# A change to a kernel

A Trainium2 kernel in raw Bass. Each change is traced through the code before it is run; then its result is given, and at the end why.

## The inputs

From the reference program:

~~~python
kernel_name = 'mk_gnn_resnorm_d4_gnn_r32_d0b686'
~~~

The reference program's inputs, by name, type and shape:

~~~text
x: float32 [3125, 256]
src: int32 [50000]
dst: int32 [50000]
edge_attr_3: float32 [50000, 3]
edge_weight: float32 [50000]
L0_gnn_weight: float32 [512, 256]
L0_gnn_bias: float32 [256]
L1_gnn_W: float32 [256, 256]
L1_gnn_a_src: float32 [8, 32]
L1_gnn_a_dst: float32 [8, 32]
L1_gnn_edge_W: float32 [256, 3]
L1_gnn_edge_b: float32 [256]
L1_gnn_bias: float32 [256]
L2_gnn_W_gcn: float32 [256, 64]
L2_gnn_b_gcn: float32 [64]
L2_gnn_g0: float32 [64]
L2_gnn_beta0: float32 [64]
L2_gnn_W1: float32 [64, 256]
L2_gnn_a_src1: float32 [4, 64]
L2_gnn_a_dst1: float32 [4, 64]
L2_gnn_b1: float32 [256]
L2_gnn_g1: float32 [256]
L2_gnn_beta1: float32 [256]
L2_gnn_W2: float32 [256, 256]
L2_gnn_a_src2: float32 [4, 64]
L2_gnn_a_dst2: float32 [4, 64]
L2_gnn_b2: float32 [256]
L2_gnn_g2: float32 [256]
L2_gnn_beta2: float32 [256]
L3_gnn_l0_w1: float32 [256, 256]
L3_gnn_l0_b1: float32 [256]
L3_gnn_l0_g1: float32 [256]
L3_gnn_l0_be1: float32 [256]
L3_gnn_l0_w2: float32 [256, 256]
L3_gnn_l0_b2: float32 [256]
L3_gnn_l0_g2: float32 [256]
L3_gnn_l0_be2: float32 [256]
L3_gnn_l1_w1: float32 [256, 256]
L3_gnn_l1_b1: float32 [256]
L3_gnn_l1_g1: float32 [256]
L3_gnn_l1_be1: float32 [256]
L3_gnn_l1_w2: float32 [256, 256]
L3_gnn_l1_b2: float32 [256]
L3_gnn_l1_g2: float32 [256]
L3_gnn_l1_be2: float32 [256]
L3_gnn_l2_w1: float32 [256, 256]
L3_gnn_l2_b1: float32 [256]
L3_gnn_l2_g1: float32 [256]
L3_gnn_l2_be1: float32 [256]
L3_gnn_l2_w2: float32 [256, 256]
L3_gnn_l2_b2: float32 [256]
~~~

## The kernel

This version passes the check below. Parts that the changes do not touch are left out, as marked.

~~~python
from contextlib import ExitStack
import concourse.bass as bass
from concourse import mybir
P = 128
N = 3125
NT = 25
NP = NT * P
E = 50000
ET = 392
EB, EQ = 4, 98
S = ET + NT - 1
SB, SQ = 4, 104
UN, HU = 16, 8
AU = 32
# ... lines 15 to 18 left out
CARRY = NC * CW - ET + 1
# ... lines 20 to 22 left out
HOLD, GRP = 8, 5
# ... lines 24 to 29 left out
GW = 272
# ... lines 31 to 38 left out
QU = 4
AK = 2 * 32 + 3 * 4
# ... lines 41 to 49 left out
AX = mybir.AxisListType
# ... lines 51 to 55 left out
def build(nc, a):
    with ExitStack() as ctx:
        def sb(name, shape, dt=F32):
            return ctx.enter_context(nc.sbuf_tensor(name, shape, dt))
        def sem(name):
            return ctx.enter_context(nc.semaphore(name))
        def dram(name, shape, dt=F32):
            return nc.dram_tensor(name, shape, dt).ap()
        shared_sb = sb("shared_sb", [P, UN * GW + 2 * NP])
# ... lines 65 to 72 left out
        alpha = score_sb[:, NT * GW:NT * GW + S * 8].rearrange("p (s h) -> p s h", s=S)
# ... lines 74 to 92 left out
        iota_p = sb("iota_p", [P, 1])
        iota_m = sb("iota_m", [P, 1])
        ident = sb("ident", [P, P])
        before = sb("before", [P, P])
        ones = sb("ones", [P, P])
# ... lines 98 to 116 left out
        flat_s = shared_sb[:, 0:UN * GW]
        flat_o = onehot[:, :, :].rearrange("p u w -> p (u w)")
        attr_c = flat_s[0:AK, 0:QU * P].bitcast(BF16).rearrange("p (h k e) -> p h k e", h=2, k=QU)
        lo_hot = flat_s[:, 512:512 + UN * NT].rearrange("p (u t) -> p u t", u=UN)
        MIX1, MIX2 = NT + D // 8 + 1, NT + 3
        mixed1 = shared_sb[:, 6656:6656 + 2 * QU * 8 * MIX1].rearrange("p (r u h w) -> p r u h w", r=2, u=QU, h=8)
# ... lines 123 to 129 stand in the diff
        flat_h = score_sb[:, 0:NT * GW]
        wide = flat_a[:, 16 * GW:16 * GW + UN * P].bitcast(BF16).rearrange("p (q n e) -> p q n e", q=UN // QU, n=2)
        src_b = flat_a[:, 0:152].bitcast(BF16)[:, 0:3 * 4 * NT].rearrange("p (m h t) -> p m h t", m=3, h=4)
# ... lines 133 to 154 left out
        hot_t0 = flat_o[:, 0:1024].rearrange("p (h e) -> p h e", h=2)
# ... lines 156 to 179 left out
        ring = {"gcn": shared_sb[:, 0:HOLD * GRP * CW // 2].bitcast(BF16).rearrange("p (r c w) -> p r c w", r=HOLD, c=GRP),
# ... lines 181 to 196 left out
        ps = ctx.enter_context(nc.psum_tensor("ps", [P, 8, 512], F32))
        table = [dram(f"table{k}", (NP, D)) for k in range(3)]
        t_adj = dram("t_adj", (ACELLS, 1), BF16)
        t_key = dram("t_key", (S, P))
# ... lines 201 to 212 stand in the diff
        step_mm = sem("step_mm")
        step_acc = sem("step_acc")
        w_ready = sem("w_ready")
        dv = sem("dv")
        moved = [sem(f"moved{k}") for k in range(NACC)]
        attr_in = [sem(f"attr_in{h}") for h in range(2)]
        key_in = [sem(f"key_in{h}") for h in range(2)]
        adj_in = [sem(f"adj_in{r}") for r in range(HOLD)]
        adj_used = sem("adj_used")
        def runs(end, *names):
            return [(n + end, c) for n, c in names]
        def by_layer(name, *counts):
            return [(f"{name}{k}", c) for k, c in enumerate(counts)]
        turns = [(n, NT) for n in ("x2", "gcnt", "gatt1", "gatt2", "l2r", "x3", "gint0", "gint1")]
        dense = ("gcn", "gin0", "gin1", "gin2")
        parts = [(f"{c}{n}", 1 if c else (5 if n == "gcn" else NT)) for n in dense for c in ("", "c")]
        products = [(n, NT) for n in ("gcn", "gat1", "gat2", "gin_last")]
        gin = [(n, 2 * len(NODE_CHUNKS)) for n in ("gin_mm1_0", "gin_mm2_0", "gin_mm1_1", "gin_mm2_1", "gin_mm1_2")]
        norms = [(n, 1) for n in ("gcn", "gat1", "gat2", "gin0a", "gin0b", "gin1a", "gin1b", "gin2a")]
        rooted = [("ln0", NG)] + [(n, 1) for n in ("deg", "ln1", "bn_gcn", "bn_gat1", "bn_gat2", "ln2", "bn_gin0a", "bn_gin0b",
                                   "bn_gin1a", "bn_gin1b", "bn_gin2a", "ln3")]
        shared = [runs("_tp", *turns), runs("_ev", *turns), runs("_mm", *products), runs("_ev", *products),
                  gin, runs("_ev", *gin), [("var_" + n, c) for n, c in rooted], [("std_" + n, c) for n, c in rooted],
                  [("bnsc_" + n, c) for n, c in norms],
                  by_layer("al_t", 8, 4, 4), by_layer("scan_f", 8, 4, 4), by_layer("scan_r", 8, 4, 4), by_layer("peak_t", 8, 4, 4),
                  by_layer("peak_ev", 8, 4, 4), by_layer("ends", 2, 2, 2), by_layer("carried", 2, 2, 2), by_layer("carry_t", 2, 2, 2),
                  by_layer("segs_done", 1, 1, 1), by_layer("lrelu", 1, 1, 1), by_layer("alpha_sub", 1, 1, 1), by_layer("exp", 1, 1, 1),
                  by_layer("scores", 1, 1, 1), by_layer("ln", NG, 1, 1, 1), by_layer("gin_z", 1, 1, 1), by_layer("gin_h", 1, 1),
                  [(f"elu_neg{k}", 2) for k in (1, 2)], [(f"elu_exp{k}", 2) for k in (1, 2)],
                  [(f"{n}{k}", 1) for k in (1, 2) for n in ("gat_in", "self_sub", "gat_out")] + [("elu2", 1)],
                  [("self_w1", 1), ("self_w2", 1)],
# ... lines 244 to 249 stand in the diff
            base, signal = 0, sem("s_" + group[0][0])
            for name, n in group:
                stage[name] = (signal, base)
                base += n
        def done(name):
            if name not in stage:
                stage[name] = (sem("s_" + name), 0)
            return stage[name][0]
        def count(name, n):
            return done(name), stage[name][1] + n
        block = ctx.enter_context(nc.Block())
        IDX = {n: i for i, n in enumerate(ROWS)}
        COL = {n: i for i, n in enumerate(COLS)}
# ... lines 263 to 273 left out
        turn_at = {k: n for n, k in enumerate(turn_order)}
        product_at = {k: n for n, k in enumerate(product_order)}
# ... lines 276 to 287 left out
        def _(sp):
# ... lines 289 to 297 left out
            first = NP - CARRY
# ... lines 299 to 323 left out
            def on_each(t, first, n):
                return t[bass.ds(first, n), :].rearrange("s e -> (s e)").unsqueeze(0).to_broadcast([P, n * P])
            sp.wait_ge(*count("key_out", 32))
            with sp.Fori(0, L0IT) as i:
                for q in range(L0N):
                    k, h = L0N * i + q, q % 2
                    sp.wait_ge(*count("key_used", k + 1))
                    sp.sem_inc(done("sp_go"), 1)
                    sp.dma_start(wide_key[:, h, :], on_each(t_key, i * L0U + q * L0H, L0H)).then_inc(key_in[h], 16)
                    sp.wait_ge(*count("l0_hot", k + 1))
                    sp.wait_ge(*count("l0_eq", k + 1))
                    sp.sem_inc(done("sp_go"), 1)
                    sp.dma_start(wide0[:, h, :], on_each(t_drel, i * L0U + q * L0H, L0H)).then_inc(wide0_in[h], 16)
                    sp.dma_start(wide_src[:, h, :], on_each(t_src, i * L0U + q * L0H, L0H)).then_inc(src_in[h], 16)
# ... lines 338 to 340 left out
            for g in range(NG):
# ... lines 342 to 346 left out
                for k in range(NACC):
                    into = flat_a[:, g * GRP * D:(g + 1) * GRP * D] if k == 0 else group_in[g][:, k - 1, :]
                    put(into.rearrange("p (t d) -> p t d", t=GRP), t_neigh[k][g * GRP * P:(g + 1) * GRP * P, :].rearrange("(t p) d -> p t d", p=P),
# ... lines 350 to 372 stand in the diff
                    at = lap * NC * GRP + j
                    if at >= HOLD:
                        sp.wait_ge(adj_used, at - HOLD + 1)
# ... lines 376 to 383 left out
            ring_in("gcn", 0, 0, NC * GRP)
            score_rows(1)
            sp.wait_ge(*count("gcn_mm", NT))
            put(weights[:, 2:4, 0:D], a["L2_gnn_W2"].rearrange("(c p) n -> p c n", p=P), done("ld_gat2"))
            score_rows(2)
            for l in range(3):
# ... lines 390 to 396 left out
                put(weights[:, 0:2, 0:D], a[f"L3_gnn_l{l}_w1"].rearrange("(c p) n -> p c n", p=P), done(f"ld_gin{l}"))
                put(weights[:, 2:4, 0:D], a[f"L3_gnn_l{l}_w2"].rearrange("(c p) n -> p c n", p=P), done(f"ld_gin{l}"))
# ... lines 399 to 405 left out
        def _(pool):
# ... lines 407 to 410 left out
            pool.iota(iota_p[:, :], [[0, 1]], 0, 1, allow_small_or_imprecise_dtypes=True).then_inc(done("iota"), 1)
            pool.memset(ones[:, :], 1.0).then_inc(done("iota"), 1)
            pool.wait_ge(*count("te", 1))
            for b in range(SB):
                at = bass.IndirectOffsetOnAxis(ap=te_i[:, b:b + 1], axis=0)
                pool.indirect_dma_start(key_i[:, b, :], None, a["dst2"], at).then_inc(done("key_rows"), 16)
                pool.indirect_dma_start(srow_i[:, b, :], None, a["src2"], at).then_inc(done("src_rows"), 16)
# ... lines 418 to 424 stand in the diff
                for u in range(L0H):
                    if not first:
                        pool.wait_ge(moved[u], 16 * k)
                    pool.sem_inc(done("l0_prev" if u == L0H - 1 else "pool_go"), 1)
                    pool.indirect_dma_start(t_neigh[u], bass.IndirectOffsetOnAxis(ap=idx_b[:, q * L0H + u:q * L0H + u + 1], axis=0),
                                            msg[:, q * L0H + u, :], None, compute_op=ALU.add).then_inc(moved[u], 16)
            pool.sem_inc(done("l0_prev"), 3)
            pool.wait_ge(*count("zero_tab", 16 * NACC * (NT + 1)))
            l0_scatter(0, 0, first=True)
            with pool.Fori(0, L0IT - 1) as i:
                for q in range(1, L0N + 1):
                    l0_scatter(L0N * i + q, q % L0N)
            for q in range(1, L0N):
                l0_scatter(L0N * (L0IT - 1) + q, q)
# ... lines 439 to 452 stand in the diff
                pool.wait_ge(*count("dst_mm", 3))
                pool.sem_inc(done("pool_go"), 1)
                for j in range(EDGES_T):
                    if j >= NACC:
                        pool.wait_ge(moved[j % NACC], 16 * (L0K + j // NACC))
                    pool.indirect_dma_start(t_adj, bass.IndirectOffsetOnAxis(ap=adj_x[:, j:j + 1], axis=0), counts[:, j:j + 1],
                                            None).then_inc(moved[j % NACC], 16)
            def carry_ends(name, ready):
                pool.wait_ge(*ready)
                for i, n in enumerate(SEQ):
                    if i >= 2:
                        pool.wait_ge(*count("agg_mm_" + name, i - 1))
                    pool.sem_inc(done("pool_go"), 1)
                    for k in range(CT):
                        last = pool.tensor_scalar(ends_at[:, i % 2, k, :], iota[:, :], carry_d[:, n, k:k + 1], None, ALU.is_equal)
# ... lines 468 to 473 stand in the diff
                        pool.wait_ge(idx_ready, (S // HU) * g + 4 * i + h + 1)
                        pool.sem_inc(done("pool_go"), 1)
                        for c in (2 * h, 2 * h + 1):
# ... lines 477 to 482 left out
                            pool.sem_inc(done("pool_go"), 1)
                            for u in range(c * GU, c * GU + GU):
                                pool.indirect_dma_start(slots[:, u, 0:w], None, tab, bass.IndirectOffsetOnAxis(ap=idx_a[:, u:u + 1], axis=0)
                                                        ).then_inc(gath[c] if c < NACC else moved[c - NACC], 16)
            adjacency()
# ... lines 488 to 494 stand in the diff
        @block.tensor
        def _(pe):
            pe.sem_inc(step_mm, AU)
            pe.sem_inc(done("l0_pre"), 2)
            pe.sem_inc(done("enc_free"), 2)
            pe.sem_inc(done("src_mm"), 2)
            pe.sem_inc(done("dst_mm"), 2)
            pe.sem_inc(done("l0_x"), 2)
            tn_regs = [pe.alloc_register(f"pe_tn{u}") for u in range(UN)]
            def tiles_of(first, n):
                pe.load(tn_regs[0:n], tn_i[0:1, bass.ds(first, n)])
# ... lines 506 to 516 left out
            for b in range(EB):
                mm = pe.matmul(ps[:, 0, 0:S], ones[0:EQ, :], mask_t[:, b, :], start=(b == 0), stop=(b == EB - 1))
            for o in range(SB):
                for b in range(EB):
                    mm = pe.matmul(ps[0:SQ, 1, o:o + 1], mask_t[:, b, o * SQ:(o + 1) * SQ], ones[0:EQ, 0:1],
# ... lines 522 to 578 left out
            def first_layer_nodes():
# ... lines 580 to 585 left out
                for g in range(NG + 2):
                    if g < NG:
                        now = range(GRP * g, GRP * g + GRP)
# ... lines 589 to 594 left out
                    if g >= 2:
                        now = range(GRP * (g - 2), GRP * (g - 2) + GRP)
# ... lines 597 to 600 left out
                        for t in now:
# ... lines 602 to 609 left out
            def node_rows(name, chunks, p, w, wait, n):
                pe.wait_ge(*count(wait, n))
                for t in range(NT):
                    if t >= 4:
                        pe.wait_ge(*count(name + "_ev", t - 3))
                    for j, c in enumerate(chunks):
# ... lines 616 to 619 left out
            def look_up(k, H):
                pe.wait_ge(*count(f"scores{k}", 1))
                ahead = 2 if k == 0 else 1
                with pe.Fori(0, S // UN) as i:
                    at = tiles_of(i * UN, UN)
                    for q in range(UN // QU):
                        n = 4 * (S // UN) * k + 4 * i + q
                        if k == 0:
                            pe.wait_ge(attr_in[q % 2], 48 * (2 * i + q // 2 + 1))
                            pe.wait_ge(*count("enc_done", 4 * i + q + 2))
                            for j in range(QU):
# ... lines 631 to 637 stand in the diff
                            if k == 0:
# ... lines 639 to 651 stand in the diff
                                mm = pe.matmul(ps[:, 2 + q % 2, 24 * j:24 * j + 24], hot, dst_b[:, bass.ds(at[q * QU + j], 1), :, :],
                                               start=True, stop=True)
                        mm.then_inc(done("dst_mm"), 1)
                pe.wait_ge(*count("dst_used", 4 * (S // UN) * (k + 1) + 2))
            def max_segments(k, H):
                pe.wait_ge(*count(f"lrelu{k}", 1))
                for h in range(H):
                    if h >= 4:
                        pe.wait_ge(*count(f"scan_f{k}", h - 3))
                    for b in range(SB):
                        mm = pe.transpose(ps[0:SQ, h % 4, b * P:(b + 1) * P], alpha[:, b * SQ:(b + 1) * SQ, h], ident[:, :])
# ... lines 663 to 680 left out
            def add_up(g, w):
                with pe.Fori(0, S // AU) as i:
# ... lines 683 to 791 left out
            for l in range(3):
# ... lines 793 to 800 left out
                pe.wait_ge(*count(f"ld_gin{l}", 32))
                def gin_mm(name, w0, src):
                    n = 0
                    for n0, w in NODE_CHUNKS:
                        for m in range(DC):
                            if n >= 4:
                                pe.wait_ge(*count(name + "_ev", n - 3))
                            for c in range(DC):
                                mm = pe.matmul(ps[:, 4 + n % 4, 0:w], weights[:, w0 + c, m * P:(m + 1) * P], src[:, c, n0:n0 + w],
# ... lines 810 to 818 left out
                else:
                    node_rows("gin_last", (2, 3), P, D, f"gin_z{l}", 1)
        @block.scalar
# ... lines 822 to 827 stand in the diff
                act.wait_ge(key_in[h], 8 * (k - h) + 16)
                act.wait_ge(*count("key_eq", k + 1))
                for j in range(L0H):
                    last = act.activation(key_gap[:, j * P:(j + 1) * P], wide_key[:, h, j * P:(j + 1) * P], ACT.Abs,
                                          bias=adj_nf[:, bass.ds(i * L0U + q * L0H + j, 1)])
# ... lines 833 to 835 left out
                act.activation(key_eq[:, h, :], key_gap, ACT.Relu, bias=ones[:, 0:1], scale=-1.0).then_inc(done("key_eq"), 1)
                act.wait_ge(*count("l0_pre", k + 3))
                act.wait_ge(*count("l0_prev", k + 1))
                act.activation(msg[:, q * L0H:q * L0H + L0H, :].rearrange("p u d -> p (u d)"),
                               ps[:, 4 + 2 * h:6 + 2 * h, :].rearrange("p b d -> p (b d)"), ACT.Copy).then_inc(done("l0_evac"), 1)
            act.sem_inc(done("key_eq"), 1)
# ... lines 842 to 844 left out
            with act.Fori(0, NT) as i:
                act.dma_start(by_source[:, :, bass.ds(i, 1), :].rearrange("p n c w -> p n (c w)"), nothing).then_inc(done("adj_zero"), 16)
# ... lines 847 to 850 left out
            def turned(name, n_tiles, p, c, dst, bank=0):
                for t in range(n_tiles):
                    act.wait_ge(*count(name + "_tp", t + 1))
                    act.activation(dst[0:p, 0:c, t * P:(t + 1) * P], ps[0:p, bank + t % 4, 0:c * P].rearrange("p (c n) -> p c n", c=c),
                                   ACT.Copy).then_inc(done(name + "_ev"), 1)
# ... lines 856 to 859 left out
            def rows_out(name, w, scale=None):
                for t in range(NT):
                    act.wait_ge(*count(name + "_mm", t + 1))
                    act.activation(hrows[:, t, 0:w], ps[:, 4 + t % 4, 0:w], ACT.Copy,
                                   scale=1.0 if scale is None else scale(t)).then_inc(done(name + "_ev"), 1)
            def encoded():
                with act.Fori(0, S // UN) as i:
                    for q in range(UN // QU):
                        n = 4 * i + q
# ... lines 869 to 874 stand in the diff
                        act.wait_ge(*count("dst_used", 4 * i + q + 1))
# ... lines 876 to 890 stand in the diff
            def first_indices(g):
                for h in range(AU // HU):
                    index(g, 0, h)
            def indices(g):
                with act.Fori(1, S // AU) as i:
                    for h in range(AU // HU):
                        index(g, i, h)
            def split(name, n, src, p0, rest, p1, ready):
                for t in range(n + 1):
                    if t < n:
                        act.wait_ge(*ready(t))
                        act.activation(p0(t), src(t), ACT.Copy).then_inc(done("p0_" + name), 1)
                    if t > 0:
                        act.wait_ge(*count("rest_" + name, t))
                        act.activation(p1(t - 1), rest(t - 1), ACT.Copy).then_inc(done("p1_" + name), 1)
            def weights_of(k, H):
                for h in range(H):
                    act.wait_ge(*count(f"peak_t{k}", h + 1))
                    act.activation(peak[:, :, h], ps[:, h % 4, 0:S], ACT.Copy).then_inc(done(f"peak_ev{k}"), 1)
                act.wait_ge(*count(f"alpha_sub{k}", 1))
                act.activation(alpha[:, :, 0:H], alpha[:, :, 0:H], ACT.Exp).then_inc(done(f"exp{k}"), 1)
            def turned_tile(kind, t, dst):
                n = turn_at[kind, t]
                act.wait_ge(*count("node_turn", n + 1))
                act.activation(dst, ps[:, n % 4, 0:D].rearrange("p (c n) -> p c n", c=DC), ACT.Copy).then_inc(done("node_turn_ev"), 1)
            def first_layer_nodes():
                for g in range(NG + 2):
# ... lines 918 to 920 left out
                    if 1 <= g <= NG:
                        now = slice(GRP * (g - 1), GRP * g)
                        act.wait_ge(*count("var_ln0", g))
                        act.activation(small[:, now, 1], small[:, now, 0], ACT.Sqrt).then_inc(done("std_ln0"), 1)
                    if g >= 2:
                        now = range(GRP * (g - 2), GRP * (g - 2) + GRP)
# ... lines 927 to 930 left out
                        for t in now:
                            turned_tile("l1", t, cols[:, :, t * P:(t + 1) * P])
                        for t in now:
                            n = product_at["l1", t]
                            act.wait_ge(*count("node_mm", n + 1))
                            act.activation(hrows[:, t, 0:GW], ps[:, 4 + n % 4, 0:GW], ACT.Copy).then_inc(done("l1_ev"), 1)
# ... lines 937 to 949 left out
            rows_out("gcn", 64, lambda t: deg[:, t, 1:2])
            five = lambda g: slice(GRP * g, GRP * g + GRP)
            split("gcn", 5, lambda g: hrows[:, five(g), 0:64], lambda g: h_gcn[:, five(g), 0, :], lambda g: rest_gcn[:, five(g), :],
# ... lines 953 to 958 left out
            act.activation(cols[0:64, 0, :], cols[0:64, 0, :], ACT.Identity, bias=bnsc[0:64, 0, 1:2],
                           scale=bnsc[0:64, 0, 0:1]).then_inc(done("gat_in1"), 1)
# ... lines 961 to 967 stand in the diff
                act.wait_ge(*count(f"self_sub{k}", 1))
                act.activation(small[:, :, 0:4], small[:, :, 0:4], ACT.Exp).then_inc(done(f"self_w{k}"), 1)
# ... lines 970 to 975 left out
            def biased(name, dst, bias):
                n = 0
                for n0, w in NODE_CHUNKS:
                    for m in range(DC):
                        act.wait_ge(*count(name, n + 1))
                        act.activation(dst[:, m, n0:n0 + w], ps[:, 4 + n % 4, 0:w], ACT.Identity,
                                       bias=vec(bias, m)).then_inc(done(name + "_ev"), 1)
                        n += 1
            def relu_scaled(name, buf, ready):
                act.wait_ge(*count("bnsc_" + name, 1))
                for c in range(DC):
                    last = act.activation(buf[:, c, :], buf[:, c, :], ACT.Relu, bias=bnsc[:, c, 1:2], scale=bnsc[:, c, 0:1])
                last.then_inc(done(ready), 1)
            for l in range(3):
# ... lines 990 to 995 left out
                act.activation(c_gin[:, :, :], ps[:, 0:2, :], ACT.Copy).then_inc(done(f"carry_ev_gin{l}"), 1)
# ... lines 997 to 1008 left out
        def _(dve):
# ... lines 1010 to 1014 left out
            dve.sem_inc(step_acc, RING)
            for name, n in (("src_used", 2), ("dst_used", 2), ("l0_eq", 2), ("l0_msg", 2), ("l0_hot", 2), ("key_used", 2), ("counted", 2)):
                dve.sem_inc(done(name), n)
# ... lines 1018 to 1115 left out
            dve.tensor_scalar(trash_p, iota_p[:, :], float(TRASH), None, ALU.add).then_inc(done("pre"), 1)
            dve.wait_ge(*count("pre", 1))
            def l0_hot(k, h):
                dve.wait_ge(wide0_in[h], 8 * (k - h) + 16)
                dve.wait_ge(*count("l0_x", k + 1))
                dve.tensor_scalar(hot_t0[:, h, :], wide0[:, h, :], iota_p[:, :], None, ALU.is_equal).then_inc(done("l0_hot"), 1)
            def l0_quarter(k, q, last=False):
                h = q % 2
                half = slice(h * L0H, h * L0H + L0H)
                now = bass.ds(k * L0H, L0H)
# ... lines 1126 to 1129 left out
                dve.tensor_tensor(eq[:, half, :], wide_src[:, h, :].rearrange("p (u e) -> p u e", u=L0H),
                                  src_xf[:, now].unsqueeze(2).to_broadcast([P, L0H, P]), ALU.is_equal).then_inc(done("l0_eq"), 1)
# ... lines 1132 to 1141 left out
                dve.tensor_reduce(cnt, v, AX.X, ALU.add).then_inc(done("l0_dv"), 1)
                dve.tensor_scalar(l0d, src_xf[:, now], -1.0, trash_p, ALU.mult, ALU.add).then_inc(done("l0_dv"), 1)
# ... lines 1144 to 1147 left out
                dve.tensor_tensor(idx_b[:, q * L0H:q * L0H + L0H], l0m, src_xf[:, now], ALU.add).then_inc(done("l0_sidx"), 1)
                dve.wait_ge(*count("key_eq", k + 2))
                dve.tensor_reduce(counted_f[:, now], key_eq[:, h, :].rearrange("p (u e) -> p u e", u=L0H), AX.X, ALU.add).then_inc(done("counted"), 1)
# ... lines 1151 to 1172 left out
            def fold(k, H, p, chunks, src_row, dst_row, loaded):
# ... lines 1174 to 1178 left out
                for j, r in enumerate((src_row, dst_row)):
                    link(dve.tensor_tensor(folded[0:p, 0:n, :], w[:, :, 0:D], row(r)[0:p, :].unsqueeze(1).to_broadcast([p, n, D]), ALU.mult))
                    last = dve.tensor_reduce(w[:, :, D + 8 * j:D + 8 * j + H], folded[0:p, 0:n, :].rearrange("p c (h d) -> p c h d", h=H),
                                             AX.X, ALU.add)
# ... lines 1183 to 1185 left out
            def node_scores(k, H, name):
# ... lines 1187 to 1189 left out
                else:
# ... lines 1191 to 1193 left out
                    dve.tensor_copy(src_b[:, 0, :, :], src)
                    link(dve.tensor_copy(dst_b[:, :, 0, :], node_s[:, :, 8:16]))
                    dve.tensor_tensor(src_r, src, src_b[:, 0, :, :], ALU.subtract)
                    link(dve.tensor_tensor(dst_r, node_s[:, :, 8:16], dst_b[:, :, 0, :], ALU.subtract))
                    dve.tensor_copy(src_b[:, 1, :, :], src_r)
                    link(dve.tensor_copy(dst_b[:, :, 1, :], dst_r))
                    dve.tensor_tensor(src_b[:, 2, :, :], src_r, src_b[:, 1, :, :], ALU.subtract)
                    dve.tensor_tensor(dst_b[:, :, 2, :], dst_r, dst_b[:, :, 1, :], ALU.subtract).then_inc(done(f"scores{k}"), 1)
            def edge_scores(k, H):
# ... lines 1203 to 1208 stand in the diff
                    dve.wait_ge(*count("sc_dv", first + per * i + 1))
                    for q in range(quarters):
                        n = 4 * (S // UN) * k + 4 * i + q
                        now = bass.ds(i * UN + q * QU, QU)
                        hot = lo_hot[:, q * QU:(q + 1) * QU, :].unsqueeze(2).to_broadcast([P, QU, H, NT])
                        mix1, mix2 = mixed1[:, q % 2], mixed2[:, q % 2]
                        if q >= 2:
                            dve.wait_ge(*count("sc_dv", first + per * i + q))
                        dve.wait_ge(*count("src_mm", n + 3))
                        if k == 0:
                            for b in range(2):
                                last = dve.tensor_tensor(mix1[:, 2 * b:2 * b + 2, :, 0:NT],
                                                         ps[:, b, 0:2 * NT * H].rearrange("p (u h t) -> p u h t", u=2, h=H),
                                                         hot[:, 2 * b:2 * b + 2], ALU.mult)
                            last.then_inc(done("src_used"), 1)
                            dve.wait_ge(*count("enc_done", 4 * i + q + 3))
                            dve.wait_ge(*count("dst_mm", n + 3))
                            dve.tensor_copy(mix1[:, :, :, NT + 32:NT + 33], ps[:, 4:8, D + 8:D + 16].unsqueeze(3))
                            last = dve.tensor_tensor(mix1[:, :, :, NT:NT + 32], enc[:, q * QU:q * QU + QU, :].rearrange("p u (h d) -> p u h d", h=8),
                                                     ps[:, 4:8, 0:D].rearrange("p u (h d) -> p u h d", h=8), ALU.mult)
                            last.then_inc(done("dst_used"), 1)
                            dve.wait_ge(*count("src_used", n + 3))
                            dve.wait_ge(*count("dst_used", n + 3))
                            dve.tensor_reduce(alpha[:, now, :], mix1, AX.X, ALU.add).then_inc(done("sc_dv"), 1)
                        else:
                            dve.tensor_tensor(mix2[:, :, :, 0:NT], ps[:, q % 2, 0:QU * NT * H].rearrange("p (u h t) -> p u h t", u=QU, h=H),
# ... lines 1235 to 1245 stand in the diff
                dve.scalar_tensor_tensor(al, al, 0.2, al, ALU.mult, ALU.max).then_inc(done(f"lrelu{k}"), 1)
                dve.wait_ge(*count(f"lrelu{k}", 1))
                for h in range(H):
# ... lines 1249 to 1287 left out
            def add_up(g, w, H):
                columns = ps[:, 7, 0:P]
                link(dve.tensor_copy(columns, iota[:, 0:P]))
                def prepare(i, h):
                    half, pair = slice(h * HU, h * HU + HU), slice(h % 2 * HU, h % 2 * HU + HU)
                    now = bass.ds(i * AU + h * HU, HU)
# ... lines 1294 to 1299 left out
                    dve.tensor_tensor(onehot[:, pair, :], columns.unsqueeze(1).to_broadcast([P, HU, P]),
                                      drel[:, now].unsqueeze(2).to_broadcast([P, HU, P]), ALU.is_equal).then_inc(oh_ready, 1)
# ... lines 1302 to 1353 left out
            def first_layer_nodes():
# ... lines 1355 to 1366 left out
                def spread(g):
                    now = range(GRP * g, GRP * g + GRP)
# ... lines 1369 to 1374 left out
                    for t in now:
                        last = dve.bn_aggr(mv[:, t, :], stats[:, t, 0:6])
                    link(last)
                    now = slice(GRP * g, GRP * g + GRP)
                    dve.tensor_scalar(small[:, now, 0], mv[:, now, 1], LN_EPS, None, ALU.add).then_inc(done("var_ln0"), 1)
                def centred(g):
                    now = slice(GRP * g, GRP * g + GRP)
                    dve.wait_ge(*count("std_ln0", g + 1))
                    link(dve.reciprocal(small[:, now, 2], small[:, now, 1]))
                    dve.scalar_tensor_tensor(small[:, now, 3], mv[:, now, 0], -1.0, small[:, now, 2], ALU.mult, ALU.mult).then_inc(done("ln0"), 1)
# ... lines 1385 to 1387 left out
                dve.memset(attr_c[:, :, :, :], 0.0).then_inc(done("attr_clear"), 1)
# ... lines 1389 to 1400 left out
                        centred(g - 2)
            first_layer_nodes()
            node_scores(0, 8, "l1_ev")
            edge_scores(0, 8)
            softmax(0, 8)
            link(dve.memset(slots[:, :, D + 8:D + 9], 1.0))
            add_up(0, D + 9, 8)
            link(dve.tensor_scalar(small[:, :, :], accum[:, :, D:D + 8], 1e-10, None, ALU.max))
            link(dve.reciprocal(small[:, :, :], small[:, :, :]))
            acc4 = accum[:, :, 0:D].rearrange("p t (h d) -> p t h d", h=8)
# ... lines 1411 to 1414 left out
            dve.sem_inc(done("var_deg"), 1)
# ... lines 1416 to 1419 left out
            split("gcn", 5, lambda g: hrows[:, five(g), 0:64], lambda g: h_gcn[:, five(g), 0, :], lambda g: rest_gcn[:, five(g), :],
                  lambda g: h_gcn[:, five(g), 1, :], lambda g: h_gcn[:, five(g), 2, :])
            dve.wait_ge(adj_used, GRP)
            dve.tensor_reduce(c_gcn, ps[:, 0:4, 0:192].rearrange("p v (m d) -> p v d m", m=3), AX.X, ALU.add).then_inc(done("carry_ev_gcn"), 1)
# ... lines 1424 to 1426 left out
            for i, n in enumerate(SEQ):
                dve.wait_ge(*count("agg_mm_gcn", i + 1))
                w = 1 if i == 0 else 4
                last = dve.tensor_reduce(accum[:, 4 * n:4 * n + w, 0:64],
                                         ps[:, 4 * (i % 2):4 * (i % 2) + w, 0:192].rearrange("p v (m d) -> p v d m", m=3), AX.X, ALU.add)
# ... lines 1432 to 1443 left out
            for k in (1, 2):
# ... lines 1445 to 1456 left out
                dve.sem_inc(done(f"self_sub{k}"), 1)
# ... lines 1458 to 1477 left out
                dve.sem_inc(done("gat_in2" if k == 1 else "elu2"), 1)
# ... lines 1479 to 1551 left out
~~~

## The check

Each version is built for the chip and then run in the instruction-level simulator with its race detector on. The run must end, and the outputs must be finite and agree with the reference within bounds. A version can fail by a data race, a semaphore race, a deadlock, NaN or inf, wrong values, a read of memory that it has not written, or a refusal by the build. The simulator fills memory that was never written with NaN and refuses most reads of bytes that still belong to an earlier tile. The race detector takes semaphore waits and drains, with what follows from them, as order. Queue order serves between TensorE's matmuls and transposes, except in the row-tile case below; on another engine it does not order a compute instruction's write after an earlier compute instruction's read, whatever the distance. It also counts as data races, when nothing orders them, two engines on one PSUM bank and 32-partition quadrant, reads included; two matmuls from different row tiles of one tiling mode into one bank and quadrant; and two Pool instructions in which different Q7 cores both read or both write the same 16 partitions, the cores being counted from each operand's start partition. A wait on an engine's compute instruction covers its earlier compute instructions. Most reads of SBUF or PSUM bytes last written under another tensor's name are refused, padding included.

## Change 1, to the kernel above

~~~diff
--- before.py
+++ after.py
@@ -123,7 +123,8 @@
         mixed2 = shared_sb[:, 6656:6656 + 2 * QU * 4 * MIX2].rearrange("p (r u h w) -> p r u h w", r=2, u=QU, h=4)
         apart = flat_s[:, 3072:3072 + 2 * QU * P].rearrange("p (h e) -> p h e", h=2)
         hot_t = flat_o.rearrange("p (h n e) -> p h n e", h=2, n=2)
-        hot_b = flat_o[:, 0:2 * QU * P].bitcast(BF16).rearrange("p (h n e) -> p h n e", h=2, n=2)
+        hot_b = flat_o[:, :].bitcast(BF16).rearrange("p (q n e) -> p q n e", q=UN // QU, n=2)
+        hot_k = flat_s[:, 1024:1024 + 2 * QU * P].bitcast(BF16).rearrange("p (h n e) -> p h n e", h=2, n=2)
         enc = accum[:, 0:16, 0:D]
         segs = accum[0:SQ, :, :].rearrange("p t w -> p (t w)")[:, 0:8 * SB * P].rearrange("p (h b e) -> p h b e", h=8, b=SB)
         flat_a = accum[:, :, :].rearrange("p t w -> p (t w)")
@@ -201,12 +202,14 @@
         t_hi = dram("t_hi", (S, P), BF16)
         t_drel = dram("t_drel", (S, P), BF16)
         t_src = dram("t_src", (S, P))
+        t_hot = dram("t_hot", (S // QU, P, 2 * QU * P), BF16)
         t_neigh = [dram(f"t_neigh{k}", (NP + P, D)) for k in range(NACC)]
         t_attr = dram("t_attr", (S, 12 * P), BF16)
         gath = [sem(f"gath{c}") for c in range(NACC)]
         wide_in = [sem(f"wide_in{q}") for q in range(UN // QU)]
         src_in = [sem(f"src_in{h}") for h in range(2)]
         wide0_in = [sem(f"wide0_in{h}") for h in range(2)]
+        hot_kept = [sem(f"hot_kept{h}") for h in range(2)]
         idx_ready = sem("idx_ready")
         msg_ready = sem("msg_ready")
         oh_ready = sem("oh_ready")
@@ -244,6 +247,7 @@
                   [("p0_" + n, c) for n, c in parts], [("rest_" + n, c) for n, c in parts],
                   [("p1_" + n, c) for n, c in parts], [("split_" + n, c) for n, c in parts],
                   [("carry_ev_" + n, 1) for n in dense], [("carry_tp_" + n, 1) for n in dense[1:]],
+                  [("ld_" + n, 16) for n in ("w0", "w1", "gcn", "gat1")], [("ld_gat2", 16)] + by_layer("ld_gin", 32, 32, 32),
                   [("ends_" + n, NC) for n in dense], [("agg_mm_" + n, NC) for n in dense], [("agg_ev_" + n, NC) for n in dense]]
         stage = {}
         for group in shared:
@@ -350,23 +354,41 @@
                         done(f"ld_neigh{g % 2}"))
             def score_rows(k):
                 sp.wait_ge(*(count("node_mm", product_at["l0", NT - 1] + 1), count("gcnt_ev", NT), count("gat_in2", 1))[k])
-                with sp.Fori(0, S // UN) as i:
+                if k == 1:
+                    for h in range(2):
+                        sp.wait_ge(hot_kept[h], 16 * (S // QU // 2) + 16)
+                if k > 0:
+                    with sp.Fori(0, S // UN) as i:
+                        for q in range(UN // QU):
+                            sp.wait_ge(*count("dst_mm", 4 * (S // UN) * k + 4 * i + q - 1))
+                            sp.sem_inc(done("sp_go"), 1)
+                            sp.dma_start(hot_b[:, q, :, :].rearrange("p n e -> p (n e)"),
+                                         t_hot[bass.ds(4 * i + q, 1), :, :].rearrange("a p e -> p (a e)")).then_inc(wide_in[q], 16)
+                    return
+                def keep(i, q):
+                    sp.wait_ge(*count("hot_k", 4 * i + q + 2))
+                    sp.sem_inc(done("sp_go"), 1)
+                    sp.dma_start(t_hot[bass.ds(4 * i + q, 1), :, :].rearrange("a p e -> p (a e)"),
+                                 hot_k[:, q % 2, :, :].rearrange("p n e -> p (n e)")).then_inc(hot_kept[q % 2], 16)
+                def fetch(i, q):
+                    sp.wait_ge(*count("hot_s", 4 * i + q + 1))
+                    sp.sem_inc(done("sp_go"), 1)
+                    for j, t in enumerate((t_hi, t_drel)):
+                        sp.dma_start(wide[:, q, j, :], on_each(t, i * UN + q * QU, QU)).then_inc(wide_in[q], 16)
+                    sp.wait_ge(*count("attr_clear", 1))
+                    sp.wait_ge(*count("enc_free", 4 * i + q + 1))
+                    for b in range(3):
+                        sp.dma_start(attr_c[32 * b:32 * b + 12, q % 2, :, :],
+                                     t_attr.rearrange("s (r e) -> r s e", r=12)[:, bass.ds(i * UN + q * QU, QU), :]
+                                     ).then_inc(attr_in[q % 2], 16)
+                for q in range(UN // QU):
+                    fetch(0, q)
+                with sp.Fori(1, S // UN) as i:
                     for q in range(UN // QU):
-                        n = 4 * (S // UN) * k + 4 * i + q
-                        sp.wait_ge(*count("hot_s", n + 1))
-                        sp.sem_inc(done("sp_go"), 1)
-                        if k > 0:
-                            sp.wait_ge(*count("hot_t", n - S // QU + 1))
-                            sp.sem_inc(done("sp_go"), 1)
-                        for j, t in enumerate((t_hi, t_drel)):
-                            sp.dma_start(wide[:, q, j, :], on_each(t, i * UN + q * QU, QU)).then_inc(wide_in[q], 16)
-                        if k == 0:
-                            sp.wait_ge(*count("attr_clear", 1))
-                            sp.wait_ge(*count("enc_free", 4 * i + q + 1))
-                            for b in range(3):
-                                sp.dma_start(attr_c[32 * b:32 * b + 12, q % 2, :, :],
-                                             t_attr.rearrange("s (r e) -> r s e", r=12)[:, bass.ds(i * UN + q * QU, QU), :]
-                                             ).then_inc(attr_in[q % 2], 16)
+                        keep(i - 1, q)
+                        fetch(i, q)
+                for q in range(UN // QU):
+                    keep(S // UN - 1, q)
             adj_view = t_adj.rearrange("(n p g w) o -> n g p (w o)", n=NC, p=P, g=NT // GRP)
             def ring_in(into, lap, first, last):
                 for j in range(first, last):
@@ -418,7 +440,6 @@
                 pool.indirect_dma_start(ew_g[:, b, :], None, a["ew2"], at).then_inc(done("ew_rows"), 16)
                 pool.indirect_dma_start(attr_g[:, b, :], None, a["attr"], at).then_inc(done("attr_rows"), 16)
             pool.sem_inc(done("hot_s"), UN // QU)
-            pool.sem_inc(done("hot_t"), UN // QU)
             def l0_scatter(k, q, first=False):
                 pool.wait_ge(*count("l0_evac", k + 3))
                 pool.wait_ge(*count("l0_sidx", k + 1))
@@ -439,14 +460,6 @@
             for u in range(L0H):
                 pool.wait_ge(moved[u], 16 * L0K)
             pool.sem_inc(done("l0_scat_all"), 1)
-            def one_hots(k):
-                with pool.Fori(0, S // UN) as i:
-                    for q in range(UN // QU):
-                        n = 4 * (S // UN) * k + 4 * i + q
-                        pool.wait_ge(wide_in[q], 32 * ((S // UN) * k + i + 1))
-                        pool.wait_ge(*count("dst_mm", n + 1))
-                        pool.sem_inc(done("pool_go"), 1)
-                        pool.tensor_scalar(hot_b[:, q % 2, 1, :], wide[:, q, 1, :], iota_p[:, :], None, ALU.is_equal).then_inc(done("hot_t"), 1)
             def adjacency():
                 pool.wait_ge(*count("adj_zero", 16 * NT))
                 pool.wait_ge(*count("counts", 1))
@@ -468,6 +481,9 @@
                     last.then_inc(done("ends_" + name), 1)
             def gathers(g, tab, w, ready, n):
                 pool.wait_ge(*count(ready, n))
+                if g == 0:
+                    for h in range(2):
+                        pool.wait_ge(hot_kept[h], 16 * (S // QU // 2) + 16)
                 pool.wait_ge(*count("sc_dv", (UN // QU + 1) * (S // UN) * (g + 1)))
                 with pool.Fori(0, S // AU) as i:
                     for h in range(AU // HU):
@@ -488,7 +504,6 @@
             gathers(0, table[0], D, "table0", 16)
             carry_ends("gcn", (step_mm, AU + S))
             for k in (1, 2):
-                one_hots(k)
                 gathers(k, table[k], D, f"table{k}", 16)
             for l in range(3):
                 carry_ends(f"gin{l}", (step_mm, AU + 3 * S) if l == 0 else count(f"agg_mm_gin{l - 1}", NC))
@@ -631,7 +646,10 @@
                                 mm = pe.matmul(ps[:, 2 + j // 2, (j % 2) * D:(j % 2) * D + D], attr_c[:, q % 2, j, :], attr_wb[:, :],
                                                start=True, stop=True)
                             mm.then_inc(done("enc_free"), 1)
-                        pe.wait_ge(*count("hot_s", n + 1 + UN // QU))
+                        if k == 0:
+                            pe.wait_ge(*count("hot_s", n + 1 + UN // QU))
+                        else:
+                            pe.wait_ge(wide_in[q], 32 * (S // UN) + 16 * ((S // UN) * (k - 1) + i + 1))
                         pe.wait_ge(*count("src_used", n + ahead))
                         for j in range(QU):
                             out = ps[:, j // 2, (j % 2) * NT * H:(j % 2 + 1) * NT * H] if k == 0 else ps[:, q % 2, j * NT * H:(j + 1) * NT * H]
@@ -639,13 +657,13 @@
                                 mm = pe.matmul(out, hot_t[:, q % 2, 0, j * P:(j + 1) * P], src_ht[:, :, :], start=True, stop=True)
                                 continue
                             for m in range(3):
-                                mm = pe.matmul(out, hot_b[:, q % 2, 0, j * P:(j + 1) * P], src_b[:, m, :, :], start=(m == 0), stop=(m == 2))
+                                mm = pe.matmul(out, hot_b[:, q, 0, j * P:(j + 1) * P], src_b[:, m, :, :], start=(m == 0), stop=(m == 2))
                         mm.then_inc(done("src_mm"), 1)
+                        pe.wait_ge(*count("dst_used", n + ahead))
                         if k > 0:
-                            pe.wait_ge(*count("hot_t", n - S // QU + 1 + UN // QU))
-                        pe.wait_ge(*count("dst_used", n + ahead))
+                            pe.wait_ge(*count("dst_copied", n - S // QU + 1))
                         for j in range(QU):
-                            hot = (hot_t if k == 0 else hot_b)[:, q % 2, 1, j * P:(j + 1) * P]
+                            hot = hot_t[:, q % 2, 1, j * P:(j + 1) * P] if k == 0 else hot_b[:, q, 1, j * P:(j + 1) * P]
                             if k == 0:
                                 mm = pe.matmul(ps[:, 4 + j, 0:GW], hot, hrows[:, bass.ds(at[q * QU + j], 1), :], start=True, stop=True)
                             else:
@@ -822,6 +840,10 @@
         def _(act):
             act.sem_inc(done("l0_evac"), 2)
             act.sem_inc(done("enc_done"), 2)
+            act.sem_inc(done("hot_k"), 1)
+            act.sem_inc(done("dst_copied"), 2)
+            for h in range(2):
+                act.sem_inc(hot_kept[h], 16)
             act.wait_ge(*count("pre", 1))
             def l0_evac(i, q):
                 k, h = L0N * i + q, q % 2
@@ -869,6 +891,7 @@
                         act.wait_ge(wide_in[q], 32 * (i + 1))
                         act.wait_ge(*count("dst_mm", n + 1))
                         act.wait_ge(*count("hot_s", n + UN // QU))
+                        act.wait_ge(*count("hot_k", n + 1))
                         act.activation(apart[:, :, :], wide[:, q, :, :], ACT.Abs, bias=iota_m[:, :]).then_inc(done("apart"), 1)
                         act.wait_ge(*count("apart", n + 1))
                         act.activation(hot_t[:, q % 2, :, :], apart[:, :, :], ACT.Relu, bias=ones[:, 0:1], scale=-1.0).then_inc(done("hot_s"), 1)
@@ -876,15 +899,18 @@
                         act.wait_ge(*count("enc_free", 4 * i + q + 3))
                         act.activation(enc[:, q * QU:q * QU + QU, :], ps[:, 2:4, :].rearrange("p b (j d) -> p (b j) d", j=2),
                                        ACT.Relu).then_inc(done("enc_done"), 1)
-            def src_one_hots(k):
+                        act.wait_ge(hot_kept[q % 2], 8 * (4 * i + q - q % 2) + 16)
+                        act.activation(hot_k[:, q % 2, :, :], apart[:, :, :], ACT.Relu, bias=ones[:, 0:1], scale=-1.0).then_inc(done("hot_k"), 1)
+            def dst_copies(k):
+                first = (UN // QU + 1) * (S // UN) * k
                 with act.Fori(0, S // UN) as i:
                     for q in range(UN // QU):
                         n = 4 * (S // UN) * k + 4 * i + q
-                        act.wait_ge(wide_in[q], 32 * ((S // UN) * k + i + 1))
-                        act.wait_ge(*count("src_mm", n + 1))
-                        act.activation(apart[:, q % 2, :], wide[:, q, 0, :], ACT.Abs, bias=iota_m[:, :]).then_inc(done("apart"), 1)
-                        act.wait_ge(*count("apart", 4 * (S // UN) * k + 4 * i + q + 1))
-                        act.activation(hot_b[:, q % 2, 0, :], apart[:, q % 2, :], ACT.Relu, bias=ones[:, 0:1], scale=-1.0).then_inc(done("hot_s"), 1)
+                        act.wait_ge(*count("dst_mm", n + 3))
+                        act.wait_ge(*count("sc_dv", first + (UN // QU + 1) * i + (q if q >= 2 else q - 1)))
+                        act.activation(mixed2[:, q % 2, :, :, NT:NT + 3],
+                                       ps[:, 2 + q % 2, 0:24 * QU].rearrange("p (u m h) -> p u h m", u=QU, m=3)[:, :, 0:4, :],
+                                       ACT.Copy).then_inc(done("dst_copied"), 1)
             def index(g, i, h):
                 act.wait_ge(step_mm, S * g + AU * i + HU * h + HU)
                 act.activation(idx_a[:, h * HU:h * HU + HU], src_x[:, bass.ds(i * AU + h * HU, HU)], ACT.Copy).then_inc(idx_ready, 1)
@@ -961,7 +987,7 @@
             for k in (1, 2):
                 rows_out(f"gat{k}", GW)
                 put_table(k)
-                src_one_hots(k)
+                dst_copies(k)
                 first_indices(k)
                 weights_of(k, 4)
                 indices(k)
@@ -1203,6 +1229,11 @@
                 quarters = UN // QU
                 per = quarters + 1
                 first = per * (S // UN) * k
+                def summed(i, q):
+                    n = 4 * (S // UN) * k + 4 * i + q
+                    dve.wait_ge(*count("src_used", n + 3))
+                    dve.wait_ge(*count("dst_copied", n - S // QU + 3))
+                    dve.tensor_reduce(alpha[:, bass.ds(i * UN + q * QU, QU), 0:4], mixed2[:, q % 2], AX.X, ALU.add).then_inc(done("sc_dv"), 1)
                 with dve.Fori(0, S // UN) as i:
                     dve.tensor_tensor(lo_hot, iota[:, 0:NT].unsqueeze(1).to_broadcast([P, UN, NT]),
                                       src_lo[:, bass.ds(i * UN, UN)].unsqueeze(2).to_broadcast([P, UN, NT]), ALU.is_equal).then_inc(done("sc_dv"), 1)
@@ -1235,11 +1266,11 @@
                                               hot, ALU.mult).then_inc(done("src_used"), 1)
                             dve.wait_ge(*count("dst_mm", n + 3))
                             d4 = ps[:, 2 + q % 2, 0:24 * QU].rearrange("p (u m h) -> p u h m", u=QU, m=3)
-                            dve.tensor_copy(mix2[:, :, :, NT:NT + 3], d4[:, :, 0:4, :])
                             dve.tensor_reduce(peak[:, now, 4:8], d4[:, :, 4:8, :], AX.X, ALU.add).then_inc(done("dst_used"), 1)
-                            dve.wait_ge(*count("src_used", n + 3))
-                            dve.wait_ge(*count("dst_used", n + 3))
-                            dve.tensor_reduce(alpha[:, now, 0:4], mix2, AX.X, ALU.add).then_inc(done("sc_dv"), 1)
+                            if q >= 1:
+                                summed(i, q - 1)
+                    if k > 0:
+                        summed(i, quarters - 1)
                 dve.wait_ge(*count("sc_dv", first + per * (S // UN)))
             def softmax(k, H):
                 al = alpha[:, :, 0:H]
~~~

### Trace

1. Hunks in order.
- Views: `hot_b` becomes four slots over all of `flat_o`; `hot_k` is new in `flat_s`, words 1024 to 2048.
- DRAM and semaphores: `t_hot` of 104 rows and `hot_kept[0..1]` are new.
- Stages: the `ld_*` names share two semaphores with bases.
- SP: `score_rows` keeps one-hots at k=0 and reloads them at k>0.
- Pool: `one_hots` and `hot_t` go; `gathers(0)` waits for `hot_kept`.
- PE: k>0 waits on `wide_in` and `dst_copied`, and `hot_b` is indexed by q.
- ACT: initial increments, a `hot_k` write in `encoded`, and `dst_copies` in place of `src_one_hots`.
- DVE: `summed` trails by one quarter, and the copy of banks 2 and 3 into `mixed2` leaves DVE.

2. Sizes. S = 392+24 = 416, so there are 26 trips of 4 quarters, 104 in all. `hot_k` holds 2*2*512 = 2048 bf16, which is 1024 words, at 1024..2048. `lo_hot` ends at 512+400 = 912, `apart` starts at 3072, `attr_c` ends at 512, and `mixed1` starts at 6656. These do not overlap. `hot_b` is 4*2*512 bf16 = 2048 words, the UN*P of `onehot`. Each row of `t_hot` has 1024 bf16 per partition, matching both DMAs.

3. Does the k=0 pipeline stall? `hot_s` starts at 4 and `enc_free` at 2. `fetch(0,3)` needs `enc_free` 4, so PE quarter 1 encodes; that needs `enc_done` 3, from ACT quarter 0. ACT quarter 2 waits for `hot_kept[0]` >= 8*2+16 = 32, meaning `keep(0,0)`. SP reaches it after `fetch(0,3)`, and it needs `hot_k` 2, given by ACT quarter 0. `fetch(1,1)` needs `enc_free` 6 (PE quarter 3), which needs `enc_done` 5, and ACT increments that in quarter 2 before its `hot_kept` wait. `fetch(1,2)` needs PE quarter 4, whose `enc_done` 6 follows ACT quarter 3; that quarter's predecessor is released by `keep(0,0)`. The last four keeps need only ACT increments. No cycle appears.

4. Can `hot_kept` be met by the wrong DMA? `keep` n+2 waits for `hot_k` n+3, which follows ACT's wait for keep n on the same parity. One DMA per semaphore is in flight. The total is 16+52*16 = 848, equal to `16 * (S // QU // 2) + 16`. The initial 16 from ACT precedes its `hot_k` increments. The overwrite of `apart` waits `hot_k` n+1, its last reader. All hold.

5. Who writes `t_hot` before SP reads it? SP itself; for k=1 it waits for both `hot_kept` at 848, and the full count means the data has landed, as the Trainium skill's DMA page says. k=2 follows that.

6. Reuse of `hot_b` slot q at quarter n: the wait is `dst_mm` >= n-1. With PE's initial 2, quarter n-4 brings it to n-1. PE waits `wide_in[q]` for 32*26 from k=0 plus 16 per trip: 848 at k=1, i=0. Middle trip i=13 gives 832+16*14 = 1056, and k=2, i=25 gives 832+16*52 = 1664, the exact total.

7. The `ld_*` groups: bases are 0, 16, 32 and 48 in the first, and 0, 16, 48 and 80 in the second. Whether the `w0` and `w1` loads are separated in time lies in left-out lines; `ld_gat2` is visibly issued after a `gcn_mm` wait. The printed text does not settle the rest.

8. `mixed2` slots, k=1. `sc_dv` in a trip counts `lo_hot` 1, then `summed(0)` 2, `summed(1)` 3, `summed(2)` 4 and `summed(3)` 5. ACT at q=2 waits first+5i+2, so `summed(0)` has read slot 0. At q=3 it waits for 3, so slot 1 is free. At q=0 it waits for 5i-1, `summed(2)` of the previous trip; at q=1, 5i, `summed(3)`. At i=0 the values are first-1 and first, already reached. DVE writes only columns 0:NT and ACT only NT:NT+3. `summed` waits `dst_copied` n'+3 with n' local, initial 2: exactly its quarter. The slots are sound.

9. PE reuse of banks 2 and 3: for quarter n it waits `dst_used` n+1 and `dst_copied` n'+1, each the value after quarter n-2. Both readers have left before the matmul. DVE's reduce at quarter q needs of the other engines only the same quarter's matmul and ACT's copies of earlier quarters, and ACT the same, so no deadlock arises here either.

10. Are the two readers ordered against each other? ACT now runs `act.activation(mixed2[:, q % 2, ...], ps[:, 2 + q % 2, 0:24 * QU]...)`, after `dst_mm` n+3 and the `sc_dv` wait. DVE runs `dve.tensor_reduce(peak[:, now, 4:8], d4[:, :, 4:8, :], ...)`, with `d4` from `ps[:, 2 + q % 2, ...]`, after the same `dst_mm` n+3. Take k=1, i=0, q=0: both wait for `dst_mm` 107, then both read bank 2 on all 128 partitions.

11. Does another wait separate them? ACT's `sc_dv` value at q=2 is met by `summed(0)`, which DVE issues after its reduce for q=1 and before its reduce for q=2. ACT does not wait `dst_used`. DVE waits `dst_copied` for quarter q only inside `summed(q)`, after its reduce of q; the wait in `summed(q-1)` covers quarter q-1 alone. At q=0 neither side has any further wait. PE's waits order only both reads before the next write. Disjoint columns do not help: the Trainium skill's PSUM page says two engines on one bank and quadrant collide, reads against reads included. Previously DVE did both reads, so this pair is new.

12. Forecast. The k=0 pass traces through without a stall. The first clear fault is the unordered ACT and DVE read of bank 2 at the first quarter of layer 1, repeated in every quarter of k=1 and k=2. The `ld_*` merge stays unproved and ranks below it. A PSUM bank data race is expected.

Verdict before the run: it fails with a data race (chance of passing: 4 in 100).

### Result

The version failed with a data race.

~~~text
RaceCondition: Single-core race (core 0)
WRITE(shared_sb) without proper synchronization with prior op READ(shared_sb) that updates hot_kept0 to 848, but this WRITE only waited on hot_kept0 >= 832. The prior op is SDMA packets on HWDGE queue of SP (qSPDynamicHW) engines 0,1,2,3,4,5,6,7,8,9,10,11,12,13,14,15 (#1078 on engine 0).
Prior Instruction I-475 :  SP DMACopy out=[dt.bfloat16@t_hot_set+13369344:[[1024, 128], [1, 1024]]] in=[dt.bfloat16@shared_sb_set+2048:[[21504, 128], [1, 1024]]] queue=qSPDynamicHW mode=Copy oob_is_err=True cce_op=AluOpType.bypass single_packet=False ant_dge_precooked=True  update:S[hot_kept0]+=16
Current Instruction I-14277 : DVE Memset wait:S[dv]>=120 out=[dt.float32@shared_sb_set+264:[[10752, 128], [272, 32]]] mode=Const constant=1065353216  update:S[dv]++1
~~~

## Trying a fix

The prior op is SP's `keep` of quarter 102: 13369344 is 102 * 131072 elements of `t_hot`, and its source is `hot_k[:, 0]`, from word 1024 of `shared_sb`. It raises `hot_kept0` to 848. ACT's last even-quarter wait is 8 * 102 + 16 = 832, all that reaches DVE. DVE then runs `link(dve.memset(slots[:, :, D + 8:D + 9], 1.0))`, whose words 264 + 272k include 1080, inside `hot_k`. The new `hot_k` placement set this off; only Pool's `gathers` got the full wait. DVE needs it for both parities before the memset. Elsewhere its work need not wait for the last keeps. Steps 10 and 11 of the trace found a second fault, the unordered ACT and DVE reads of banks 2 and 3; ACT's copy must follow DVE's reduce.

~~~diff
--- before.py
+++ after.py
@@ -907,5 +907,5 @@
                     for q in range(UN // QU):
                         n = 4 * (S // UN) * k + 4 * i + q
-                        act.wait_ge(*count("dst_mm", n + 3))
+                        act.wait_ge(*count("dst_used", n + 3))
                         act.wait_ge(*count("sc_dv", first + (UN // QU + 1) * i + (q if q >= 2 else q - 1)))
                         act.activation(mixed2[:, q % 2, :, :, NT:NT + 3],
@@ -1435,4 +1435,6 @@
             edge_scores(0, 8)
             softmax(0, 8)
+            for h in range(2):
+                dve.wait_ge(hot_kept[h], 16 * (S // QU // 2) + 16)
             link(dve.memset(slots[:, :, D + 8:D + 9], 1.0))
             add_up(0, D + 9, 8)
~~~

At 848 on both semaphores every keep has read `hot_k`, and SP's last keeps need only ACT, so DVE cannot stall there. For layers 1 and 2, `dst_used` n + 3 comes from DVE's reduce of the same quarter, itself behind `dst_mm` n + 3. That reduce needs ACT only up to quarter n - 2, so no cycle forms. The remaining risk is the merged `ld_*` semaphores and users of the upper half of `flat_o` in left-out lines; passing is more likely than not. Chance of passing: 72 in 100.

The patched version passed the check.

The pass confirms the two waits together; neither hunk ran alone, and the patched version was not run on a chip. Both order real accesses, so the faults are cured. ACT's copy no longer overlaps DVE's reduce of that quarter, an overlap that bank rules forbid. "only Pool's `gathers` got the full wait" is false: `score_rows(1)` has it too. "ACT only up to quarter n - 2" is false at q = 0 of a later trip, where DVE has waited for n - 1; "must follow" is too strong, since either order serves.

## Why change 1 failed

The rule that decides the case is in the check: a compute write to bytes that an SP DMA reads needs a wait that covers the DMA's last read. On the chip too, only the full completion count shows that a DMA is finished, as step 5 has it. Before the change, no DMA read these words as `hot_k`.

ACT's count of one keep fewer reaches DVE through `dve.wait_ge(*count("enc_done", 4 * i + q + 3))` at quarter 103: ACT raises `enc_done` for that quarter after its wait for 832 in quarter 102. The hazard is real on a chip, where a clobbered one-hot would be reloaded for layers 1 and 2. The softmax between leaves slack, so whether it strikes is not known.

The second fault has its own rule: two engines may not read one PSUM bank and quadrant unordered, whatever the columns. The check states it, and the Trainium skill's PSUM page gives it for the chip. Before the change DVE did both reads itself.

The trace in hindsight. The outcome was right by another cause: steps 10 and 11 decided it with the ACT and DVE reads of PSUM bank 2, which no run reported. They hold under the check's rule. Step 12 is false in "The first clear fault is the unordered ACT and DVE read of bank 2": the memset after layer 0's softmax comes earlier. Step 4 is false in "`keep` n+2 waits for `hot_k` n+3": `keep` of quarter m waits for `hot_k` m+2, so the count is n+4, which ACT's quarter n+2 gives after its wait for keep n. Its conclusion of one DMA in flight per semaphore stands. "The initial 16 from ACT precedes its `hot_k` increments" is false of the first, `act.sem_inc(done("hot_k"), 1)`, which does no harm because every `keep` waits for at least 2. Step 9 is false in "and ACT the same", since ACT also waits for `sc_dv`; that wait names only earlier sums, so no deadlock follows. Step 4 counted 848 correctly but did not ask which later writers of those words wait for it, and step 2 compared `hot_k` with other views but not with `slots`, whose definition is left out. The patched version's pass also settles step 7's doubt about the `ld_*` merge, for the simulator.

To carry over. When a change adds a DMA that reads a scratch region shared by several views, list every later writer of those bytes on every engine, small memsets included, and check that each is ordered, by its own wait or by one that it follows from, after the full count of the last DMA that reads its bytes, not the count before it.
